# A change to a kernel

A Trainium2 kernel in Tile for eight cores. Each change is traced through the code before it is run; then its result is given, and at the end why.

## The reference

~~~python
import numpy as np
import jax
import jax.numpy as jnp
def _softmax(x, axis=-1):
    return jax.nn.softmax(x, axis=axis)
def _gelu(x):
    return jax.nn.gelu(x, approximate=True)
def _silu(x):
    return jax.nn.silu(x)
def _sigmoid(x):
    return jax.nn.sigmoid(x)
def _layernorm(x, axis=-1, eps=1e-05):
    m = jnp.mean(x, axis=axis, keepdims=True)
    v = jnp.var(x, axis=axis, keepdims=True)
    return (x - m) / jnp.sqrt(v + eps)
def _scatter_add(tgt, idx, src, axis=0):
    return tgt.at[idx].add(src)
def _segment_sum(src, seg, n):
    return jax.ops.segment_sum(src, seg, n)
kernel_name = 'mk_flamingo_gated_d1_seqx_r8_ab13e3'
def setup_float32(seed: int=0):
    np.random.seed(seed)
    _w = jnp.asarray
    def _rec_inputs():
        import jax
        import jax.numpy as jnp
        _rk = jax.random.key(0)
        x = 0.0002417 + 0.9998 * jax.random.normal(jax.random.fold_in(_rk, 1), (16, 64, 128), jnp.float32)
        _lenS = 64 - jax.random.randint(jax.random.fold_in(_rk, 7), (16,), 0, max(1, 64 // 4) + 1, jnp.int32)
        _lenS2 = 64 - jax.random.randint(jax.random.fold_in(_rk, 8), (16,), 0, max(1, 64 // 4) + 1, jnp.int32)
        _ctx_1024P = jax.random.normal(jax.random.fold_in(_rk, 11), (16, 16, 128), jnp.float32)
        _ctx_1024c = jax.random.dirichlet(jax.random.fold_in(_rk, 511), 0.3 * jnp.ones((16,), jnp.float32), (16, 64))
        _ctx_1024t = jnp.einsum('bsk,bkd->bsd', _ctx_1024c, _ctx_1024P)
        _ctx_1024t = _ctx_1024t * jax.lax.rsqrt(jnp.mean(jnp.square(_ctx_1024t)) + 1e-12) * 0.953939
        ctx_1024 = 7.22013e-05 + 1.00017 * (_ctx_1024t + 0.3 * jax.random.normal(jax.random.fold_in(_rk, 611), (16, 64, 128), jnp.float32))
        _g = jax.random.normal(jax.random.fold_in(_rk, 9001), (2, 1), jnp.float32)
        _g = jnp.sign(_g) * jnp.maximum(jnp.abs(_g), 1.0) + (_g == 0) * 1.0
        g_xattn = _g[0]
        g_ffn = _g[1]
        return (x, ctx_1024, g_xattn, g_ffn)
    x, ctx_1024, g_xattn, g_ffn = _rec_inputs()
    def _L0_xattn_setup():
        import jax, jax.numpy as jnp
        import numpy as np
        D_MODEL = 128
        B, S = (4, 256)
        key = jax.random.key(0)
        ks = jax.random.split(key, 10)
        s = 1.0 / np.sqrt(D_MODEL)
        return {'k': jax.random.normal(ks[0], (B, S, D_MODEL), jnp.float32), 'v': jax.random.normal(ks[1], (B, S, D_MODEL), jnp.float32), 'q': jax.random.normal(ks[2], (B, S, D_MODEL), jnp.float32), 'Wk': jax.random.normal(ks[3], (D_MODEL, D_MODEL), jnp.float32) * s, 'Wv': jax.random.normal(ks[4], (D_MODEL, D_MODEL), jnp.float32) * s, 'bv': jnp.zeros((D_MODEL,), jnp.float32), 'Wq': jax.random.normal(ks[5], (D_MODEL, D_MODEL), jnp.float32) * s, 'bq': jnp.zeros((D_MODEL,), jnp.float32), 'Wo': jax.random.normal(ks[6], (D_MODEL, D_MODEL), jnp.float32) * s, 'bo': jnp.zeros((D_MODEL,), jnp.float32)}
    _L0_xattn_all = _L0_xattn_setup()
    _L0_xattn_in = {k: v for k, v in _L0_xattn_all.items() if k in ('Wk', 'Wv', 'bv', 'Wq', 'bq', 'Wo', 'bo')}
    del _L0_xattn_all
    def _L0_ffn_setup():
        import jax, jax.numpy as jnp
        import numpy as np
        NUM_EXPERTS = 8
        TOP_K = 2
        key = jax.random.key(0)
        ks = jax.random.split(key, 6)
        B, S, D, F = (2, 256, 128, 512)
        E = NUM_EXPERTS
        sd = 1.0 / np.sqrt(D)
        sf = 1.0 / np.sqrt(F)
        return {'x': jax.random.normal(ks[0], (B, S, D), dtype=jnp.float32), 'gate_w': jax.random.normal(ks[1], (E, D), dtype=jnp.float32) * sd, 'w1': jax.random.uniform(ks[2], (F, E, D), dtype=jnp.float32, minval=-sd, maxval=sd), 'b1': jax.random.uniform(ks[3], (E, F), dtype=jnp.float32, minval=-sd, maxval=sd), 'w2': jax.random.uniform(ks[4], (D, E, F), dtype=jnp.float32, minval=-sf, maxval=sf), 'b2': jax.random.uniform(ks[5], (E, D), dtype=jnp.float32, minval=-sf, maxval=sf)}
    _L0_ffn_all = _L0_ffn_setup()
    _L0_ffn_in = {k: v for k, v in _L0_ffn_all.items() if k in ('gate_w', 'w1', 'b1', 'w2', 'b2')}
    del _L0_ffn_all
    return {'x': x, 'ctx_1024': ctx_1024, 'g_xattn': g_xattn, 'g_ffn': g_ffn, 'L0_xattn_Wk': _L0_xattn_in['Wk'], 'L0_xattn_Wv': _L0_xattn_in['Wv'], 'L0_xattn_bv': _L0_xattn_in['bv'], 'L0_xattn_Wq': _L0_xattn_in['Wq'], 'L0_xattn_bq': _L0_xattn_in['bq'], 'L0_xattn_Wo': _L0_xattn_in['Wo'], 'L0_xattn_bo': _L0_xattn_in['bo'], 'L0_ffn_gate_w': _L0_ffn_in['gate_w'], 'L0_ffn_w1': _L0_ffn_in['w1'], 'L0_ffn_b1': _L0_ffn_in['b1'], 'L0_ffn_w2': _L0_ffn_in['w2'], 'L0_ffn_b2': _L0_ffn_in['b2']}
def reference_float32(x, ctx_1024, g_xattn, g_ffn, L0_xattn_Wk, L0_xattn_Wv, L0_xattn_bv, L0_xattn_Wq, L0_xattn_bq, L0_xattn_Wo, L0_xattn_bo, L0_ffn_gate_w, L0_ffn_w1, L0_ffn_b1, L0_ffn_w2, L0_ffn_b2):
    import jax
    import jax.numpy as jnp
    def _L0_xattn_ref(k, v, q, Wk, Wv, bv, Wq, bq, Wo, bo):
        import jax, jax.numpy as jnp
        import numpy as np
        D_MODEL = 128
        B, S = (4, 256)
        kp = jnp.einsum('bsd,ed->bse', k, Wk)
        vp = jnp.einsum('bsd,ed->bse', v, Wv) + bv
        qp = jnp.einsum('bsd,ed->bse', q, Wq) + bq
        scale = 1.0 / jnp.sqrt(jnp.float32(kp.shape[-1]))
        scores = jnp.einsum('bqd,bkd->bqk', qp, kp) * scale
        probs = jax.nn.softmax(scores, axis=-1)
        ctx = jnp.einsum('bqk,bkd->bqd', probs, vp)
        return jnp.einsum('bqd,ed->bqe', ctx, Wo) + bo
    def _L0_ffn_ref(x, gate_w, w1, b1, w2, b2):
        import jax, jax.numpy as jnp
        import numpy as np
        NUM_EXPERTS = 8
        TOP_K = 2
        logits = jnp.einsum('bsd,ed->bse', x, gate_w)
        probs = jax.nn.softmax(logits, axis=-1)
        topk_probs, topk_idx = jax.lax.top_k(probs, TOP_K)
        oh = jax.nn.one_hot(topk_idx, NUM_EXPERTS, dtype=x.dtype)
        h = jnp.einsum('bsd,fed,bske->bskf', x, w1, oh)
        h = h + jnp.take(b1, topk_idx, axis=0)
        h = jax.nn.gelu(h)
        y = jnp.einsum('bskf,def,bske->bskd', h, w2, oh)
        y = y + jnp.take(b2, topk_idx, axis=0)
        out = jnp.sum(y * topk_probs[..., None], axis=-2)
        return out
    x = x + jnp.tanh(g_xattn[0]) * _L0_xattn_ref(ctx_1024, ctx_1024, _layernorm(x, axis=-1), L0_xattn_Wk, L0_xattn_Wv, L0_xattn_bv, L0_xattn_Wq, L0_xattn_bq, L0_xattn_Wo, L0_xattn_bo)
    x = x + jnp.tanh(g_ffn[0]) * _L0_ffn_ref(_layernorm(x, axis=-1), L0_ffn_gate_w, L0_ffn_w1, L0_ffn_b1, L0_ffn_w2, L0_ffn_b2)
    return x
_drawn_inputs = setup_float32
def setup_float32(seed=0):
    import zlib
    import numpy as np
    out = dict(_drawn_inputs(seed))
    spreads = {'L0_xattn_bv': (0.0, 0.1), 'L0_xattn_bq': (0.0, 0.39), 'L0_xattn_bo': (0.0, 0.1)}
    factors = {'L0_ffn_b1': 7.97, 'L0_ffn_b2': 5.598}
    for name, (base, spread) in spreads.items():
        noise = np.random.default_rng([zlib.crc32(name.encode()), seed]).standard_normal(out[name].shape)
        drawn = base * np.exp(spread * noise) if base else spread * noise
        out[name] = jnp.asarray(drawn.astype(out[name].dtype))
    for name, factor in factors.items():
        out[name] = (out[name] * factor).astype(out[name].dtype)
    return out
def setup_inputs():
    return {k: jnp.asarray(v).astype(jnp.bfloat16) for k, v in setup_float32(0).items()}
def reference(**inputs):
    out = reference_float32(**{k: v.astype(jnp.float32) for k, v in inputs.items()})
    return jax.tree.map(lambda v: v.astype(jnp.bfloat16), out)
~~~

## The kernel

This version passes the check below.

~~~python
from concourse import mybir
AF = mybir.ActivationFunctionType
OP = mybir.AluOpType
ET = mybir.EngineType
F32 = mybir.dt.float32
BF = mybir.dt.bfloat16
I32 = mybir.dt.int32
AX = mybir.AxisListType
E, F, D, T, C = 8, 512, 128, 128, 4
EPS = 1e-5
EXPERTS = [0, 1, 4, 5, 2, 3, 6, 7]
ORDER = """
warm:T warm:T warm:T warm:T warm:T warm:T stats:V warm:T warm:T warm:T aggr:V warm:T warm:T v1:V
xcb:V r1:P bt_p:T0 cT_p:T1 xT_p:T2 bt:S warm:T cT:V nr1:P xT:S u_p:T3 tr11:T4 sd1:P tr12:T4 ub:V
g_p:T5 oc_p:T6 xcf:P tr10:T4 gk:S c_p:T3 oc:V tr13:T4 tr22:T7 cs:V s_p:T0 bvb:P m_p:T1 th0:S tr20:T7
ttr:V tr23:T7 mT:S tr21:T7 cp1:V br_p:T2 exp:S vo_p:T5 cp2:S gwT_p:T6 mx:V snd1:P pT_p:T3 sm:V vo:S
bi0:T0 xbc:V snd2:P bi1:T1 pT:S rs0:V tbl:S gwT:V rs:V pv_p:T4 bi4:T7 xc:V bi5:T5 bi2:T2 v2:V
xfT_p:T3 s1:V r2:P xfT:S th1:S l_p:T6 hr:P xn:V top:V hb:V xnT_p:T4 mk:V xnT:V tz:S up0:T0 den:V
up1:T1 rden:V ge0:S up4:T7 ex1:V up5:T5 er:V g0:V ge1:S bi3:T3 gt:V ge4:S gT_p:T4 dn0:T6 gT:V ge5:S
dn1:T0 up2:T2 b2g_p:T1 up3:T3 ge2:S x1:V bi6:T7 bi7:T4 fo0:V ge3:S dn4:T5 fo1:V up6:T7 dn5:T1 fo4:V
ge6:S dn2:T2 fo5:V up7:T4 dn3:T6 fo2:V gea:S dn6:T3 geb:S fo3:V dna:T0 fo6:V dnb:T0 fo7:V
"""
def input_shard_spec():
    s = ("core_a", "core_b", "hbm")
    return {
        "x": (s, None, None),
        "ctx_1024": (s, None, None),
        "L0_ffn_w1": (("core_b", "hbm"), "core_a", None),
        "L0_ffn_w2": (None, "core_a", ("core_b", "hbm")),
    }
def kernel(tc, ins, outs):
    nc = tc.nc
    V, S, P, PE = nc.vector, nc.scalar, nc.gpsimd, nc.tensor
    with (
        tc.sbuf_pool(name="sb", bufs=1) as sb,
        tc.psum_pool(name="ps", bufs=1) as pp,
        tc.manual_schedule(engines={ET.PE, ET.Activation, ET.DVE, ET.Pool, ET.SP}),
    ):
        names = {}
        def t(shape, dt, name):
            names[name] = sb.tile(shape, dt, name=name)
            return names[name]
        f1 = lambda name: t([128, 1], F32, name)
        banks = [pp.tile([128, 512], F32, name=f"bank{i}") for i in range(8)]
        ps = {}
        def psum(name, bank, shape, dt=F32):
            if name not in ps:
                a = banks[bank][:] if dt == F32 else banks[bank][:].bitcast(dt)
                n = 1
                for s in shape[1:]:
                    n *= s
                a = a[0 : shape[0], 0:n]
                if len(shape) == 3:
                    a = a.rearrange("p (a b) -> p a b", b=shape[2])
                ps[name] = a
            return ps[name]
        idb = t([128, 128], BF, "idb")
        idf = t([128, 128], F32, "idf")
        cen = t([128, D + 1], BF, "cen")
        ind = t([128, C, 128], BF, "ind")
        mhalf = f1("mhalf")
        dum = f1("dum")
        x = t([T, D], BF, "x")
        cx = t([T, D], BF, "cx")
        wk = t([D, D], BF, "wk")
        wq = t([D, D], BF, "wq")
        bq = t([D, 1], BF, "bq")
        wv = t([D, D], BF, "wv")
        wo = t([D, D], BF, "wo")
        w1s = t([128, 4, D], BF, "w1s")
        w2s = t([D, 4, 128], BF, "w2s")
        gw = t([128, D], BF, "gw")
        b1 = t([128, E, 128], BF, "b1")
        b2 = t([128, D], BF, "b2")
        bv = t([D, 2], BF, "bv")
        gx = t([128, 1], BF, "gx")
        gf = t([128, 1], BF, "gf")
        gt = t([T, 128], F32, "gt")
        wm = [[t([128, 2, 128], BF, f"wm{i}{j}") for j in range(2)] for i in range(2)]
        wa = [[t([128, 8, 2, 128], BF, f"wa{i}{j}") for j in range(2)] for i in range(2)]
        every = t([128, 8, D], BF, "every")
        st = t([T, 6], F32, "st")
        mv = t([T, 2], F32, "mv")
        v1, r1, nr1, sd1 = f1("v1"), f1("r1"), f1("nr1"), f1("sd1")
        xcb = t([T, D], BF, "xcb")
        xcf = t([T, D], F32, "xcf")
        cT = t([D, T], BF, "cT")
        xT = t([D, T], BF, "xT")
        bt = t([D, D], BF, "bt")
        ub = t([D, 64], BF, "ub")
        gk = t([D, T], BF, "gk")
        cs = t([T, 64], F32, "cs")
        ns = t([T, 64], F32, "ns")
        nm = f1("nm")
        pr = t([T, 64], BF, "pr")
        oc = t([D, D + 1], BF, "oc")
        mT = t([D, D + 1], BF, "mT")
        vo = t([64, 2, D + 1], BF, "vo")
        th0, th1 = f1("th0"), f1("th1")
        sm, rs0, rs = f1("sm"), f1("rs0"), f1("rs")
        pT = t([64, T], BF, "pT")
        bvb = t([D, 2, T], BF, "bvb")
        xbc = t([T, D], F32, "xbc")
        mx = f1("mx")
        xc = t([T, D], F32, "xc")
        s1 = f1("s1")
        xsq = t([T, D], F32, "xsq")
        v2, r2, hr = f1("v2"), f1("r2"), f1("hr")
        xn = t([T, D], BF, "xn")
        xnT = t([D, T], BF, "xnT")
        xfT = t([D, T], F32, "xfT")
        gwT = t([D, E], F32, "gwT")
        top = t([T, 8], F32, "top")
        hb = f1("hb")
        mk = t([T, E], F32, "mk")
        tz = t([T, E], F32, "tz")
        den = t([T, E], F32, "den")
        rden = t([T, E], F32, "rden")
        ex1 = t([T, E], F32, "ex1")
        es, er = f1("es"), f1("er")
        g0 = t([T, E], F32, "g0")
        gT = t([128, T], BF, "gT")
        act = [t([128, C, T], BF, f"act{e}") for e in range(E)]
        acc = [t([T, D], F32, f"acc{i}") for i in range(E)]
        yo = t([T, D], BF, "yo")
        SP = nc.sync
        col = lambda n: ins[n][:].unsqueeze(1)
        bc = lambda n: ins[n][:].unsqueeze(0).to_broadcast([128, 1])
        tok = lambda n: ins[n][:, :, :].rearrange("b s d -> (b s) d")
        V.memset(idf[:], 0.0)
        V.memset(dum[:], 0.0)
        V.memset(mhalf[:], -0.5)
        V.memset(cen[:, D : D + 1], 1.0 / D)
        P.affine_select(out=idf[:], in_=idf[:], compare_op=OP.not_equal, fill=1.0, base=0, pattern=[[-1, 128]], channel_multiplier=1)
        S.activation(dum[:], dum[:], AF.Exp)
        V.memset(b1[:], 0.0)
        V.tensor_copy(idb[:], idf[:])
        V.tensor_scalar(cen[:, 0:D], idf[:], -1.0 / D, None, OP.add)
        V.memset(gw[:], 0.0)
        V.memset(b2[:], 0.0)
        V.memset(gt[:], 0.0)
        V.tensor_copy(ind[:], idf[:, 0:C].unsqueeze(2).to_broadcast([128, C, 128]))
        SP.dma_start(out=x[:], in_=tok("x"))
        SP.dma_start(out=wk[:], in_=ins["L0_xattn_Wk"][:, :])
        SP.dma_start(out=wq[:], in_=ins["L0_xattn_Wq"][:, :])
        SP.dma_start(out=w1s[:], in_=ins["L0_ffn_w1"][:, :, :])
        SP.dma_start(out=wo[:], in_=ins["L0_xattn_Wo"][:, :])
        SP.dma_start(out=w2s[:], in_=ins["L0_ffn_w2"][:, :, :])
        SP.dma_start(out=wv[:], in_=ins["L0_xattn_Wv"][:, :])
        SP.dma_start(out=gx[:], in_=bc("g_xattn"))
        SP.dma_start(out=b1[0:C, :, :], in_=ins["L0_ffn_b1"][:, :].rearrange("e (c p) -> c e p", p=128))
        SP.dma_start(out=gw[0:E, :], in_=ins["L0_ffn_gate_w"][:, :])
        SP.dma_start(out=gf[:], in_=bc("g_ffn"))
        SP.dma_start(out=b2[0:E, :], in_=ins["L0_ffn_b2"][:, :])
        P.dma_start(out=cx[:], in_=tok("ctx_1024"))
        P.dma_start(out=bq[:], in_=col("L0_xattn_bq"))
        P.dma_start(out=bv[:, 0:1], in_=col("L0_xattn_bv"))
        P.dma_start(out=bv[:, 1:2], in_=col("L0_xattn_bo"))
        halves = [slice(0, 64), slice(64, 128)]
        mm = PE.matmul
        def copy(g, out, in_):
            (S.copy if g == "S" else V.tensor_copy)(out, in_)
        step = {}
        def do(f):
            step[f.__name__] = f
        def simple(name, f):
            step[name] = f
        if True:
            simple("stats", lambda g, k: V.bn_stats(st[:], x[:]))
            simple("aggr", lambda g, k: V.bn_aggr(mv[:], st[:]))
            simple("v1", lambda g, k: V.tensor_scalar(v1[:], mv[:, 1:2], EPS, None, OP.add))
            simple("xcb", lambda g, k: V.tensor_scalar(xcb[:], x[:], mv[:, 0:1], None, OP.subtract))
            simple("r1", lambda g, k: P.tensor_tensor(r1[:], v1[:], mhalf[:], OP.pow))
            simple("nr1", lambda g, k: P.tensor_scalar(nr1[:], r1[:], -1.0, 0.0, OP.mult, OP.add))
            simple("sd1", lambda g, k: P.tensor_scalar(sd1[:], v1[:], r1[:], 1.0, OP.mult, OP.mult))
            simple("xcf", lambda g, k: P.tensor_scalar(xcf[:], x[:], mv[:, 0:1], None, OP.subtract))
            simple("bt_p", lambda g, k: mm(psum("bt", k, [D, D]), wk[:], wq[:], start=True, stop=True))
            simple("bt", lambda g, k: S.activation(bt[:], ps["bt"], AF.Copy, scale=D**-0.5))
            simple("cT_p", lambda g, k: PE.transpose(psum("cT", k, [D, T], BF), cx[:], idb[:]))
            simple("cT", lambda g, k: copy(g, cT[:], ps["cT"]))
            simple("xT_p", lambda g, k: PE.transpose(psum("xT", k, [D, T], BF), xcb[:], idb[:]))
            simple("xT", lambda g, k: copy(g, xT[:], ps["xT"]))
            simple("u_p", lambda g, k: mm(psum("cu", k, [128, 72])[:, 64:65], wk[:], bq[:], start=True, stop=True))
            simple("ub", lambda g, k: V.tensor_scalar(ub[:], ps["cu"][:, 64:65].to_broadcast([D, 64]), D**-0.5, None, OP.mult))
            simple("g_p", lambda g, k: mm(psum("g", k, [D, T]), bt[:], cT[:], start=True, stop=True))
            simple("gk", lambda g, k: copy(g, gk[:], ps["g"]))
            simple("c_p", lambda g, k: [mm(ps["cu"][q, 0:64], ub[:], cT[:, q], start=True, stop=True) for q in halves])
            simple("cs", lambda g, k: V.tensor_scalar(cs[:], ps["cu"][:, 0:64], sd1[:], None, OP.mult))
            simple("s_p", lambda g, k: [mm(psum("s", k, [T, 64])[q, :], xT[:, q], gk[:, q], start=True, stop=True) for q in halves])
            simple("ttr", lambda g, k: V.tensor_tensor_reduce(out=ns[:], in0=ps["s"], in1=cs[:], scale=nr1[:], scalar=3.0e38, op0=OP.add, op1=OP.min, accum_out=nm[:]))
            simple("exp", lambda g, k: S.activation(pr[:], ns[:], AF.Exp, scale=-1.0, bias=nm[:]))
            simple("tbl", lambda g, k: S.preload_act_table(AF.Gelu_apprx_tanh))
            simple("sm", lambda g, k: V.tensor_reduce(sm[:], pr[:], AX.X, OP.add))
            simple("th0", lambda g, k: S.activation(th0[:], gx[:], AF.Tanh))
            simple("rs0", lambda g, k: V.reciprocal(rs0[:], sm[:]))
            simple("rs", lambda g, k: V.tensor_scalar(rs[:], rs0[:], th0[:], None, OP.mult))
            simple("pT_p", lambda g, k: PE.transpose(psum("pT", k, [64, T], BF), pr[:], idb[:]))
            simple("pT", lambda g, k: copy(g, pT[:], ps["pT"]))
            simple("oc_p", lambda g, k: mm(psum("oc", k, [D, D + 1]), wo[:], cen[:], start=True, stop=True))
            simple("oc", lambda g, k: copy(g, oc[:], ps["oc"]))
            simple("m_p", lambda g, k: mm(psum("m", k, [D, D + 1]), wv[:], oc[:], start=True, stop=True))
            simple("mT", lambda g, k: copy(g, mT[:], ps["m"]))
            simple("vo_p", lambda g, k: [mm(psum("vo", k, [64, 2, D + 1])[:, b, :], cT[:, halves[b]], mT[:], start=True, stop=True) for b in range(2)])
            simple("vo", lambda g, k: copy(g, vo[:], ps["vo"]))
            simple("bvb", lambda g, k: P.tensor_copy(bvb[:], bv[:].unsqueeze(2).to_broadcast([D, 2, T])))
            def br_p(g, k):
                mm(psum("br", k, [T, D + 1]), bvb[:, 0, :], oc[:], start=True, stop=False)
                mm(ps["br"], bvb[:, 1, :], cen[:], start=False, stop=True)
            do(br_p)
            simple("xbc", lambda g, k: V.scalar_tensor_tensor(xbc[:], ps["br"][:, 0:D], th0[:], xcf[:], OP.mult, OP.add))
            simple("mx", lambda g, k: V.tensor_scalar(mx[:], ps["br"][:, D : D + 1], th0[:], mv[:, 0:1], OP.mult, OP.add))
            simple("pv_p", lambda g, k: [mm(psum("pv", k, [T, D + 1])[halves[b], :], pT[:, halves[b]], vo[:, b, :], start=True, stop=True) for b in range(2)])
            simple("xc", lambda g, k: V.scalar_tensor_tensor(xc[:], ps["pv"][:, 0:D], rs[:], xbc[:], OP.mult, OP.add))
            simple("s1", lambda g, k: V.tensor_scalar(s1[:], ps["pv"][:, D : D + 1], rs[:], mx[:], OP.mult, OP.add))
            simple("v2", lambda g, k: V.tensor_tensor_reduce(out=xsq[:], in0=xc[:], in1=xc[:], scale=1.0 / D, scalar=EPS, op0=OP.mult, op1=OP.add, accum_out=v2[:]))
            simple("r2", lambda g, k: P.tensor_tensor(r2[:], v2[:], mhalf[:], OP.pow))
            simple("hr", lambda g, k: P.tensor_scalar(hr[:], r2[:], 0.5, 0.0, OP.mult, OP.add))
            simple("xn", lambda g, k: V.tensor_scalar(xn[:], xc[:], r2[:], None, OP.mult))
            simple("xnT_p", lambda g, k: PE.transpose(psum("xnT", k, [D, T], BF), xn[:], idb[:]))
            simple("xnT", lambda g, k: copy(g, xnT[:], ps["xnT"]))
            simple("xfT_p", lambda g, k: PE.transpose(psum("xfT", k, [D, T]), xc[:], idf[:]))
            simple("xfT", lambda g, k: copy(g, xfT[:], ps["xfT"]))
            simple("gwT_p", lambda g, k: PE.transpose(psum("gwT", k, [D, 128], BF), gw[:], idb[:]))
            simple("gwT", lambda g, k: V.tensor_copy(gwT[:], ps["gwT"][:, 0:E]))
            simple("l_p", lambda g, k: mm(psum("l", k, [T, E]), xfT[:], gwT[:], start=True, stop=True))
            simple("top", lambda g, k: V.max(top[:], ps["l"]))
            simple("hb", lambda g, k: V.tensor_scalar(hb[:], top[:, 0:1], r2[:], -0.5, OP.mult, OP.mult))
            simple("mk", lambda g, k: V.tensor_scalar(mk[:], ps["l"], top[:, 1:2], None, OP.is_ge))
            simple("tz", lambda g, k: S.activation(tz[:], ps["l"], AF.Tanh, scale=hr[:], bias=hb[:]))
            simple("th1", lambda g, k: S.activation(th1[:], gf[:], AF.Tanh))
            simple("den", lambda g, k: V.tensor_scalar(den[:], tz[:], -1.0, 1.0, OP.mult, OP.add))
            simple("rden", lambda g, k: V.reciprocal(rden[:], den[:]))
            simple("ex1", lambda g, k: V.tensor_scalar(ex1[:], rden[:], 2.0, -8.0, OP.mult, OP.add, accum_out=es[:]))
            simple("er", lambda g, k: V.reciprocal(er[:], es[:]))
            simple("g0", lambda g, k: V.scalar_tensor_tensor(g0[:], ex1[:], -1.0, mk[:], OP.add, OP.mult))
            simple("gt", lambda g, k: V.tensor_scalar(gt[:, 0:E], g0[:], er[:], th1[:], OP.mult, OP.mult))
            simple("gT_p", lambda g, k: PE.transpose(psum("gT", k, [128, T]), gt[:], idf[:]))
            simple("gT", lambda g, k: copy(g, gT[:], ps["gT"]))
            simple("b2g_p", lambda g, k: mm(psum("b2g", k, [T, D]), gT[:], b2[:], start=True, stop=True))
            simple("x1", lambda g, k: V.scalar_tensor_tensor(acc[0][:], ps["b2g"], s1[:], xc[:], OP.add, OP.add))
            simple("warm", lambda g, k: mm(banks[7][:, 0:128], idb[:], idb[:], start=True, stop=True))
        for p, w in ((1, w1s), (2, w2s)):
            for c in range(4):
                simple(f"tr{p}{c}", lambda g, k, p=p, w=w, c=c: PE.transpose(psum(f"tp{p}", k, [128, 4, 128], BF)[:, c, :], w[:, c, :], idb[:]))
            def cp(g, k, p=p):
                for j in range(2):
                    d = wm[p - 1][j][:].rearrange("p c d -> p (c d)")
                    s = ps[f"tp{p}"][:, 2 * j : 2 * j + 2, :].rearrange("p c d -> p (c d)")
                    if g == "S":
                        S.copy(d.bitcast(I32), s.bitcast(I32))
                    else:
                        V.tensor_copy(d, s)
            simple(f"cp{p}", cp)
        def own(e, c):
            return 4 * (e // 4) + c, (e % 4) // 2, e % 2
        def up(g, k, e):
            for c in range(C):
                r, j, i = own(e, c)
                mm(ps[f"h{e}"][:, c, :], wa[0][j][:, r, i, :], xnT[:], start=False, stop=True, skip_group_check=True)
        def down(g, k, e, cs):
            y = psum(f"y{e}", k, [T, D])
            for c in cs:
                r, j, i = own(e, c)
                mm(y, act[e][:, c, :], wa[1][j][:, r, i, :], start=(c == 0), stop=(c == C - 1))
        def gelu(e, cs):
            S.activation(act[e][:, cs, :], ps[f"h{e}"][:, cs, :], AF.Gelu_apprx_tanh)
        for n, e in enumerate(EXPERTS):
            simple(f"bi{e}", lambda g, k, e=e: mm(psum(f"h{e}", k, [128, C, T]), b1[:, e, :], ind[:], start=True, stop=False, skip_group_check=True))
            simple(f"up{e}", lambda g, k, e=e: up(g, k, e))
            simple(f"ge{e}", lambda g, k, e=e: gelu(e, slice(0, C)))
            simple(f"dn{e}", lambda g, k, e=e: down(g, k, e, range(C)))
            nxt = yo if n == E - 1 else acc[n + 1]
            simple(f"fo{e}", lambda g, k, e=e, n=n, nxt=nxt: V.scalar_tensor_tensor(nxt[:], ps[f"y{e}"], gt[:, e : e + 1], acc[n][:], OP.mult, OP.add))
        last = EXPERTS[-1]
        simple("gea", lambda g, k: gelu(last, slice(0, 2)))
        simple("geb", lambda g, k: gelu(last, slice(2, 4)))
        simple("dna", lambda g, k: down(g, k, last, (0, 1)))
        simple("dnb", lambda g, k: down(g, k, last, (2, 3)))
        allw = [wa[0][0], wa[1][0], wa[0][1], wa[1][1]]
        with tc.collective(replica_groups=[list(range(8))], shared_outs=[w[:] for w in allw] + [every[:]], sems=5) as cc:
            def send(i, j, n):
                cc.remote_dma_broadcast_einops(
                    wa[i][j][:].rearrange("p r i f -> p r (i f)"),
                    wm[i][j][:].rearrange("p i f -> p (i f)"),
                    remote_sem=cc.sems[n],
                    repeat="R p f -> S p R f",
                )
                cc.wait_inc(cc.sems[n], 16, acquire=[wa[i][j][:]])
            def snd1(g, k):
                send(0, 0, 0)
            def snd2(g, k):
                send(1, 0, 1)
                send(0, 1, 2)
                send(1, 1, 3)
            do(snd1)
            do(snd2)
            for tok_ in ORDER.split():
                name, where = tok_.split(":")
                step[name](where[0], int(where[1:]) if where[1:] else None)
            cc.remote_dma_broadcast_einops(every[:], yo[:], remote_sem=cc.sems[4], repeat="R p f -> S p R f")
            cc.wait_inc(cc.sems[4], 16, acquire=[every[:]])
        nc.sync.dma_start(out=outs[0][:, :, :].rearrange("(r b) s d -> (b s) r d", r=8), in_=every[:])
~~~

## The check

Each version is built for the chip and then run in the instruction-level simulator with its race detector on. The run must end, and the outputs must be finite and agree with the reference within bounds. A version can fail by a data race, a semaphore race, a deadlock, NaN or inf, wrong values, a read of memory that it has not written, or a refusal by the build. The simulator fills memory that was never written with NaN and refuses most reads of bytes that still belong to an earlier tile. Tile gives a tile its slot at its first write; tiles of one tag take their slots in the order in which the code first writes them, while other ready work may be reordered; a deadlock over slots is found when the kernel is built.

## Change 1, to the kernel above

~~~diff
--- before.py
+++ after.py
@@ -10,15 +10,17 @@
 EPS = 1e-5
 EXPERTS = [0, 1, 4, 5, 2, 3, 6, 7]
 ORDER = """
-warm:T warm:T warm:T warm:T warm:T warm:T stats:V warm:T warm:T warm:T aggr:V warm:T warm:T v1:V
-xcb:V r1:P bt_p:T0 cT_p:T1 xT_p:T2 bt:S warm:T cT:V nr1:P xT:S u_p:T3 tr11:T4 sd1:P tr12:T4 ub:V
-g_p:T5 oc_p:T6 xcf:P tr10:T4 gk:S c_p:T3 oc:V tr13:T4 tr22:T7 cs:V s_p:T0 bvb:P m_p:T1 th0:S tr20:T7
-ttr:V tr23:T7 mT:S tr21:T7 cp1:V br_p:T2 exp:S vo_p:T5 cp2:S gwT_p:T6 mx:V snd1:P pT_p:T3 sm:V vo:S
-bi0:T0 xbc:V snd2:P bi1:T1 pT:S rs0:V tbl:S gwT:V rs:V pv_p:T4 bi4:T7 xc:V bi5:T5 bi2:T2 v2:V
-xfT_p:T3 s1:V r2:P xfT:S th1:S l_p:T6 hr:P xn:V top:V hb:V xnT_p:T4 mk:V xnT:V tz:S up0:T0 den:V
-up1:T1 rden:V ge0:S up4:T7 ex1:V up5:T5 er:V g0:V ge1:S bi3:T3 gt:V ge4:S gT_p:T4 dn0:T6 gT:V ge5:S
-dn1:T0 up2:T2 b2g_p:T1 up3:T3 ge2:S x1:V bi6:T7 bi7:T4 fo0:V ge3:S dn4:T5 fo1:V up6:T7 dn5:T1 fo4:V
-ge6:S dn2:T2 fo5:V up7:T4 dn3:T6 fo2:V gea:S dn6:T3 geb:S fo3:V dna:T0 fo6:V dnb:T0 fo7:V
+warm:T warm:T warm:T warm:T warm:T warm:T warm:T warm:T warm:T warm:T stats:V warm:T warm:T warm:T
+aggr:V warm:T warm:T v1:V warm:T xcb:V bt_p:T0 r1:P cT_p:T1 xT_p:T2 bt:S warm:T cT:V xT:S nr1:P
+u_p:T3 tr10:T4 tr11:T4 sd1:P ub:V g_p:T5 oc_p:T6 xcf:P tr12:T4 gk:S c_p:T3 oc:V tr13:T4 cs:V s_p:T7
+bvb:P th0:S m_p:T0 cp1:S ttr:V tr21:T1 br_p:T2 mT:S snd1:P tr22:T1 tr20:T1 tr23:T1 exp:S bi0a:T5
+xbc:V gwT_p:T6 vo_p:T3 cp2:S sm:V pT_p:T4 th1:S bi0b:T5 gwT:V vo:S snd2:P rs0:V bi1a:T7 pT:V bi1b:T7
+rs:V tbl:S bi4a:T0 mx:V pv_p:T1 bi4b:T0 xc:V bi5a:T6 bi5b:T6 bi2a:T4 bi3a:T3 v2:V xfT_p:T2 s1:V
+bi2b:T4 bi3b:T3 r2:P xfT:S l_p:T1 hr:P xn:V top:V hb:V xnT_p:T2 mk:V xnT:V tz:S up0:T5 den:V up1:T7
+rden:V ge0:S up4:T0 ex1:V up5:T6 er:V g0:V ge1:S bi6a:T2 gt:V up2:T4 ge4:S up3:T3 gT_p:T1 dn1:T5
+ge5:S gT:V bi6b:T2 dn0:T7 ge2:S b2g_p:T0 up6:T2 fo0:V bi7a:T1 ge3:S x1:V dn4:T6 bi7b:T1 fo1:V ge6:S
+dn5:T4 fo4:V dn3:T7 fo5:V dn2:T0 up7:T1 fo3:V dn6:T3 fo2:V gea:S comb:V geb:S dna:T5 fo6:V dnb:T5
+fo7:V
 """
 def input_shard_spec():
     s = ("core_a", "core_b", "hbm")
@@ -121,7 +123,7 @@
         g0 = t([T, E], F32, "g0")
         gT = t([128, T], BF, "gT")
         act = [t([128, C, T], BF, f"act{e}") for e in range(E)]
-        acc = [t([T, D], F32, f"acc{i}") for i in range(E)]
+        acc = {n: t([T, D], F32, f"acc_{n}") for n in ("x1", 0, 1, 2, 3, 4, 5, 6, "comb")}
         yo = t([T, D], BF, "yo")
         SP = nc.sync
         col = lambda n: ins[n][:].unsqueeze(1)
@@ -237,7 +239,7 @@
             simple("gT_p", lambda g, k: PE.transpose(psum("gT", k, [128, T]), gt[:], idf[:]))
             simple("gT", lambda g, k: copy(g, gT[:], ps["gT"]))
             simple("b2g_p", lambda g, k: mm(psum("b2g", k, [T, D]), gT[:], b2[:], start=True, stop=True))
-            simple("x1", lambda g, k: V.scalar_tensor_tensor(acc[0][:], ps["b2g"], s1[:], xc[:], OP.add, OP.add))
+            simple("x1", lambda g, k: V.tensor_scalar(acc["x1"][:], ps["b2g"], s1[:], None, OP.add))
             simple("warm", lambda g, k: mm(banks[7][:, 0:128], idb[:], idb[:], start=True, stop=True))
         for p, w in ((1, w1s), (2, w2s)):
             for c in range(4):
@@ -264,13 +266,16 @@
                 mm(y, act[e][:, c, :], wa[1][j][:, r, i, :], start=(c == 0), stop=(c == C - 1))
         def gelu(e, cs):
             S.activation(act[e][:, cs, :], ps[f"h{e}"][:, cs, :], AF.Gelu_apprx_tanh)
+        base = {0: xc, 4: acc[0], 2: acc[4], 1: acc["x1"], 5: acc[1], 3: acc[5], 6: acc["comb"], 7: acc[6]}
+        simple("comb", lambda g, k: V.tensor_tensor(acc["comb"][:], acc[2][:], acc[3][:], OP.add))
         for n, e in enumerate(EXPERTS):
-            simple(f"bi{e}", lambda g, k, e=e: mm(psum(f"h{e}", k, [128, C, T]), b1[:, e, :], ind[:], start=True, stop=False, skip_group_check=True))
+            for p, cc_ in (("a", slice(0, 2)), ("b", slice(2, 4))):
+                simple(f"bi{e}{p}", lambda g, k, e=e, c2=cc_: mm(psum(f"h{e}", k, [128, C, T])[:, c2, :], b1[:, e, :], ind[:, c2, :], start=(c2.start == 0), stop=False, skip_group_check=True))
             simple(f"up{e}", lambda g, k, e=e: up(g, k, e))
             simple(f"ge{e}", lambda g, k, e=e: gelu(e, slice(0, C)))
             simple(f"dn{e}", lambda g, k, e=e: down(g, k, e, range(C)))
-            nxt = yo if n == E - 1 else acc[n + 1]
-            simple(f"fo{e}", lambda g, k, e=e, n=n, nxt=nxt: V.scalar_tensor_tensor(nxt[:], ps[f"y{e}"], gt[:, e : e + 1], acc[n][:], OP.mult, OP.add))
+            dst = yo if n == E - 1 else acc[e]
+            simple(f"fo{e}", lambda g, k, e=e, dst=dst: V.scalar_tensor_tensor(dst[:], ps[f"y{e}"], gt[:, e : e + 1], base[e][:], OP.mult, OP.add))
         last = EXPERTS[-1]
         simple("gea", lambda g, k: gelu(last, slice(0, 2)))
         simple("geb", lambda g, k: gelu(last, slice(2, 4)))
~~~

### Trace

1. Hunks in diff order.
- `ORDER`: a new sequence. It moves banks (s to 7, m to 0, tp2 to 1, vo to 3, pT to 4, pv to 1, l to 1, h0 to 5, h1 to 7, h4 to 0, h5 to 6, h6 to 2, h7 to 1, new y banks), splits each `bi` into a and b, adds `comb`, and moves `cp1` to S and `pT` to V.
- `acc`: a list of 8 tiles becomes a dict of 9 F32 [128,128] tiles, 512 more bytes per partition.
- `x1`: loses the `xc` term and writes `acc["x1"]`.
- Expert loop: `base` table, `comb`, half-width bias matmuls, `dst` in place of `nxt`.

2. Names. Does every token have a step, and every step a use? The loop makes `bi{e}a` and `bi{e}b` for eight experts. `ORDER` holds both for 0, 1, 4, 5, 2, 3, 6 and 7. `up0..up7`, `ge0..ge6`, `gea`, `geb`, `dn0..dn6`, `dna`, `dnb`, `fo0..fo7` and `comb` each occur once. `c2=cc_` and `e=e` are bound as defaults, so the late-binding trap is absent. `cc_` does not shadow `cc`. Closes.

3. Banks 0 to 3, since an overwrite placed before the last reader would destroy live data.
- Bank 0: bt_p, `bt:S`, m_p, `mT:S`, bi4a/b, up4, `ge4:S`, b2g_p, `x1:V`, dn2, `fo2:V`. Each reader precedes the next writer.
- Bank 1: cT_p, `cT:V`, tr21/22/20/23, `cp2:S`, pv_p, `xc:V` and `s1:V`, l_p, `top:V`, `mk:V`, `tz:S`, gT_p, `gT:V`, bi7a/b, up7, gea, geb.
- Bank 2: xT_p, `xT:S`, br_p, `xbc:V`, `mx:V`, xfT_p, `xfT:S`, xnT_p, `xnT:V`, bi6a/b, up6, `ge6:S`. `mx` moved late, but `mx:V pv_p:T1` still precedes `xfT_p:T2`.
- Bank 3: u_p, `ub:V`, c_p, `cs:V`, vo_p, `vo:S`, bi3a/b, up3, `ge3:S`, dn6, `fo6:V`. c_p's start clears bits, not data, and column 64 was already read by `ub`.

4. Banks 4 to 7.
- Bank 4: tr10..13, `cp1:S`, pT_p, `pT:V`, bi2a/b, up2, `ge2:S`, dn5, `fo5:V`.
- Bank 5: g_p, `gk:S`, bi0a/b, up0, `ge0:S`, dn1, `fo1:V`, dna/dnb, `fo7:V`. fo1 comes well before `dna:T5`.
- Bank 6: oc_p, `oc:V`, gwT_p, `gwT:V`, bi5a/b, up5, `ge5:S`, dn4, `fo4:V`.
- Bank 7: warm, s_p, `ttr:V`, bi1a/b, up1, `ge1:S`, dn0, `fo0:V`, dn3, `fo3:V`. The last warm stands before `cT:V`, so none lands on s.
All close. Each bank is one tile, so Tile orders the cross-engine pairs from this program order.

5. Split bias. Could the b half add onto stale data, or wipe the a half? The line is `start=(c2.start == 0)`. For a: c2 = 0:2, start True, output columns 0..255. By the Trainium skill's PSUM page, the first matmul clears the written bits over the whole 2 KiB bank on the quadrants written (M = 128, all four) and sets only its own columns. For b: c2 = 2:4, start False, columns 256..511 with clear bits, so it overwrites and sets them. Order a before b holds for every expert, for example `bi2a:T4 bi3a:T3 ... bi2b:T4 bi3b:T3`, and matmuls complete in program order. No other write enters the bank in between: for h6, from `bi6a:T2` to `bi6b:T2`, the PE writes banks 4, 3, 1 and 5. For h7, only dn4 (bank 6) intervenes. Then `up` adds with start False on all four chunks, after both halves: bi6b precedes up6, bi7b precedes up7. Had b used start True, it would have cleared a's bits and up would have replaced chunks 0 and 1; it does not.

6. Shapes of the split. Output `[:, c2, :]` is [128,2,128] and moving `ind[:, c2, :]` is [128,2,128], 256 columns. For c = 2, `ind` row 2 is one over chunk 2, so `b1[2, e, :]` is added there. Same values as the full-width matmul.

7. The sum. Does anything drop out or count twice? Chain one: acc0 = xc + e0, acc4 = acc0 + e4, acc2 = acc4 + e2. Chain two: x1 = b2g + s1, acc1 = x1 + e1, acc5 = acc1 + e5, acc3 = acc5 + e3. `comb` = acc2 + acc3, acc6 = comb + e6, yo = acc6 + e7. The total is xc + s1 + b2g plus all eight experts, equal to the old sum. V order is fo0, x1, fo1, fo4, fo5, fo3, fo2, comb, fo6, fo7; each base is written earlier under its own key. `fo7` has n = 7, so dst is `yo`. Only fp32 rounding order changes.

8. Operand legality. `x1` has one PSUM tensor, a [128,1] F32 pointer and an SBUF output on V. `comb` has three SBUF F32 tiles, all starting at partition 0. `pT:V` reads bf16 PSUM, allowed. Nothing new on Pool reads PSUM.

9. `cp1:S`. This takes `S.copy(d.bitcast(I32), s.bitcast(I32))`. Could fp32 arithmetic spoil packed bf16 pairs? The Trainium skill says ScalarE computes in fp32 and does not say whether an int32 copy is exact. `cp2` takes the same call before the change on bf16 weights of half that spread (1/√512 against 1/√128). If it rounded to 24 bits, the lower bf16 of each pair would lose most of its mantissa in w2 too, a large error in half the weights, which the passing version rules out as far as the bounds allow. A small residue of doubt stays. Offsets are 0 and 512 bytes, 4-byte aligned, both sides contiguous.

10. Remaining producers. `cp1:S` precedes `snd1:P`; `cp2:S` precedes `snd2:P`, which also reads wm[0][1] from cp1. Both sends precede `up0`, the first `wa` reader. Pool order is r1, nr1, sd1, xcf, bvb, snd1, snd2, r2, hr, unchanged, so semaphores 0..3 keep their single increments in order. mT before vo_p, vo and pT before pv_p, rs before xc, gwT before l_p, hr and hb before tz, gt before gT_p, gT before b2g_p: all hold. `exp` precedes `sm` and `pT_p`.

11. Early `th1`. It reads `gf`, loaded by SP at the start, so S waits only on an issued DMA. It now sits before `tbl`, with the earlier Tanh and Exp; `tz` still comes after `tbl`. Every dependency points backward in program order, so no cycle between in-order queues forms.

12. Forecast. No fault was found. The riskiest access is the start-False bias half, closed by `start=(c2.start == 0)` with a always issued before b and the bank left alone between. The second is `cp1` on ScalarE, closed less firmly. A pass is expected.

Verdict before the run: it passes the check (chance of passing: 90 in 100).

### Result

The version passed the check.

## Why change 1 passed

A near version gave wrong values:

~~~text
AssertionError: relative error 3.907140e-02 > 2e-2
assert 0.03907140062510598 < 0.02
~~~

From that version to this one:

~~~diff
--- before.py
+++ after.py
@@ -271,5 +271,5 @@
         for n, e in enumerate(EXPERTS):
             for p, cc_ in (("a", slice(0, 2)), ("b", slice(2, 4))):
-                simple(f"bi{e}{p}", lambda g, k, e=e, c2=cc_: mm(psum(f"h{e}", k, [128, C, T])[:, c2, :], b1[:, e, :], ind[:, c2, :], start=True, stop=False, skip_group_check=True))
+                simple(f"bi{e}{p}", lambda g, k, e=e, c2=cc_: mm(psum(f"h{e}", k, [128, C, T])[:, c2, :], b1[:, e, :], ind[:, c2, :], start=(c2.start == 0), stop=False, skip_group_check=True))
             simple(f"up{e}", lambda g, k, e=e: up(g, k, e))
             simple(f"ge{e}", lambda g, k, e=e: gelu(e, slice(0, C)))
~~~

The split bias is where the change could most easily have broken. Each `h` bank is now opened by two matmuls over disjoint column halves, and `up` then adds to all four chunks with `start=False`. The line that keeps it right is `start=(c2.start == 0)`: only the a half, columns 0 to 255, clears the written bits.

The PSUM page of the Trainium skill gives the deciding rule. A matmul with the first flag clears the bits, not the data, over the whole 2 KiB bank on the quadrants it writes. A later matmul without it overwrites where the bit is clear and adds where it is set. So the b half finds clear bits in columns 256 to 511, overwrites and sets them, and `up` adds to both halves.

The near version differs only in `start=True` on both halves. Its b half cleared the bits of columns 0 to 255, so `up` for chunks 0 and 1 replaced the bias there. Half of `b1` was lost for every expert, finite and silent, hence "relative error 3.907140e-02 > 2e-2".

`ORDER` puts each a before its b, with no other write to that bank between them. The regrouped sum keeps `xc`, `s1`, `b2g` and all eight experts once each.

The trace in hindsight. The forecast was right. Step 5 decided it, and even described the near version's fault: b with start True would let `up` replace chunks 0 and 1.

Step 9 is weak: "which the passing version rules out as far as the bounds allow" infers exactness of the ScalarE int32 copy from earlier passing code. This pass, now with `cp1` on S as well, settles it for the check only; the chip remains open, not run.

Step 1's list of moved banks is short: `h2` (2 to 4), `xfT` (3 to 2), `xnT` (4 to 2), `gT` (4 to 1) and `b2g` (1 to 0) move too, though steps 3 and 4 trace them in their new banks. Step 2 asks whether every step has a use and closes, but `ge7` and `dn7` are defined and never called. `gea`, `geb`, `dna` and `dnb` do their work, as before the change, so nothing is lost.

Recounted and holding: the bank sequences in steps 3 and 4, 256 columns per half, 512 more bytes per partition for `acc`, and the two chains in step 7.

To carry over. When one bias matmul is split into column pieces of one PSUM bank and matmuls issued after all the pieces accumulate on them, check that only the first issued piece carries `start=True` and that, from that piece to the last accumulating matmul, nothing else clears the bank's bits or writes the pieces' columns.
